# A change to a kernel

A Trainium2 kernel in raw Bass. Each change is traced through the code before it is run; then its result is given, and at the end why.

## The inputs

From the reference program:

~~~python
kernel_name = 'mk_adaln_d2_jaxref_r8_a68f01'
~~~

The reference program's inputs, by name, type and shape:

~~~text
L0_attn_embedded: float32 [1, 2048, 128]
L0_attn_Wq: float32 [128, 128]
L0_attn_bq: float32 [128]
L0_attn_Wk: float32 [128, 128]
L0_attn_bk: float32 [128]
L0_attn_Wv: float32 [128, 128]
L0_attn_bv: float32 [128]
L0_attn_gamma: float32 [128]
L0_attn_beta: float32 [128]
L0_ffn_ln1_w: float32 [128]
L0_ffn_ln2_w: float32 [128]
L0_ffn_wqkv: float32 [192, 128]
L0_ffn_wo: float32 [128, 128]
L0_ffn_gate_w: float32 [8, 128]
L0_ffn_w13: float32 [8, 512, 128]
L0_ffn_w2: float32 [8, 128, 256]
L0_c: float32 [1, 128]
L0_wmod: float32 [128, 768]
L1_attn_qw: float32 [128, 128]
L1_attn_kw: float32 [128, 128]
L1_attn_vw: float32 [128, 128]
L1_attn_ow: float32 [128, 128]
L1_ffn_wqkv: float32 [2, 128, 1536]
L1_ffn_q_scale: float32 [2, 64]
L1_ffn_k_scale: float32 [2, 64]
L1_ffn_wo: float32 [2, 512, 128]
L1_ffn_ln_g: float32 [2, 128]
L1_ffn_ln_b: float32 [2, 128]
L1_ffn_w1: float32 [2, 128, 682]
L1_ffn_b1: float32 [2, 682]
L1_ffn_w2: float32 [2, 341, 128]
L1_ffn_b2: float32 [2, 128]
L1_c: float32 [1, 128]
L1_wmod: float32 [128, 768]
~~~

## The kernel

This version passes the check below. Parts that the changes do not touch are left out, as marked.

~~~python
from contextlib import ExitStack
import concourse.bass as bass
from concourse import mybir
F32 = mybir.dt.float32
BF16 = mybir.dt.bfloat16
F32R = mybir.dt.float32r
I32 = mybir.dt.int32
ACT = mybir.ActivationFunctionType
ALU = mybir.AluOpType
AX = mybir.AxisListType
P = 128
S = 2048
NT = S // P
BANK = 512
NC = S // BANK
NH = 16
HD = P // NH
NPIECE = 3
HIGH = -4096
PROD = 4 * HD
# ... lines 21 to 27 stand in the diff
NPROBS = 3
VW = HD + 1
PART = S * NH // P
NE, FF = 8, 256
LH, LD = 8, 64
INNER = LH * LD
NPAIR = LH // 2
WINDOW = 64
KEYS = P + WINDOW
HID = int(P * 4 * 2 / 3)
LN_EPS = 1e-5
NEG = -1e30
def chunk(c):
    return slice(c * BANK, (c + 1) * BANK)
def bank(psum, n, wide=1):
    return psum[:, n * BANK:(n + wide) * BANK]
def load_inputs(nc, psum, x, x_T, ident, loads):
    with ExitStack() as ctx:
        x_tok = ctx.enter_context(nc.sbuf_tensor("x_tok", [P, NT, P], F32))
        turned = [bank(psum, c) for c in range(NC)]
        x_in = ctx.enter_context(nc.semaphore("x_in"))
        loaded = ctx.enter_context(nc.semaphore("loaded"))
        turned_full = ctx.enter_context(nc.semaphore("turned_full"))
        x_done = ctx.enter_context(nc.semaphore("x_done"))
        block = ctx.enter_context(nc.Block())
        here, there = loads[0::2], loads[1::2]
        @block.sync
        def _(sp):
            sp.dma_start(x_tok[:, :, :], x[0].rearrange("(t p) f -> p t f", p=P)).then_inc(x_in, 16)
            sp.dma_start(ident[0], ident[1]).then_inc(x_in, 16)
            for to, source in here:
                sp.dma_start(to, source).then_inc(loaded, 16)
            sp.wait_ge(loaded, 16 * len(loads))
        @block.scalar
        def _(act):
            for to, source in there:
                act.dma_start(to, source).then_inc(loaded, 16)
        @block.tensor
        def _(pe):
            pe.wait_ge(x_in, 32)
            for t in range(NT):
                m = nc.tensor.transpose(turned[t // 4][:, t % 4 * P:(t % 4 + 1) * P], x_tok[:, t, :], ident[0])
                if t % 4 == 3:
                    m.then_inc(turned_full, 1)
        @block.vector
        def _(dve):
            for c in range(NC):
                dve.wait_ge(turned_full, c + 1)
                nc.vector.tensor_copy(x_T[:, chunk(c)], turned[c][:, :]).then_inc(x_done, 1)
# ... lines 77 to 83 left out
        block = ctx.enter_context(nc.Block())
        @block.tensor
        def _(pe):
            for t in range(NT):
                m = nc.tensor.transpose(turned[t // 4][:, t % 4 * P:(t % 4 + 1) * P], x_T[:, t * P:(t + 1) * P], ident)
                if t % 4 == 3:
                    m.then_inc(turned_full, 1)
        @block.vector
        def _(dve):
            for c in range(NC):
                dve.wait_ge(turned_full, c + 1)
                nc.vector.tensor_copy(x_tok[:, 4 * c:4 * c + 4, :], turned[c][:, :].rearrange("p (t f) -> p t f", f=P)).then_inc(tok_done, 1)
        @block.sync
        def _(sp):
            for c in range(NC):
                sp.wait_ge(tok_done, c + 1)
                sp.dma_start(out[0, c * BANK:(c + 1) * BANK, :].rearrange("(t p) f -> p t f", p=P),
                             x_tok[:, 4 * c:4 * c + 4, :]).then_inc(stored, 16)
            sp.wait_ge(stored, 16 * NC)
# ... lines 103 to 112 left out
        block = ctx.enter_context(nc.Block())
        @block.scalar
        def _(act):
            for l, (c, _) in enumerate(layers):
                nc.scalar.activation(c_silu[:, l:l + 1], c, ACT.Silu).then_inc(silu_done, 1)
        @block.tensor
        def _(pe):
            for l, (_, wmod) in enumerate(layers):
                pe.wait_ge(silu_done, l + 1)
                for n in range(6):
                    m = nc.tensor.matmul(mod_ps[:, l, n // 3, n % 3:n % 3 + 1], wmod[:, n * P:(n + 1) * P],
                                         c_silu[:, l:l + 1], start=True, stop=True)
            m.then_inc(mod_full, 1)
# ... lines 126 to 139 left out
def norm(nc, psum, name, src_T, out_T, averages, eps, scale, shift=None, add_to=None):
    centred = shift is not None
    centring, mean_rows, first_rows = averages[:, 0:P], averages[:, P:P + 32], averages[:, 2 * P:3 * P]
    with ExitStack() as ctx:
        sb = lambda n, s: ctx.enter_context(nc.sbuf_tensor(f"{name}_{n}", s, F32))
# ... lines 145 to 149 left out
        sem = lambda n: ctx.enter_context(nc.semaphore(f"{name}_{n}"))
# ... lines 151 to 159 left out
        block = ctx.enter_context(nc.Block())
        @block.tensor
        def _(pe):
            if centred:
                for c in range(NC):
                    nc.tensor.matmul(less_mean[c], centring, src_T[:, chunk(c)], start=True, stop=True).then_inc(mean_off, 1)
            pe.wait_ge(square_done, NC)
            for c in range(NC):
                last = nc.tensor.matmul(var[32 * c:32 * c + 32, :], mean_rows, square[:, chunk(c)], start=True, stop=True)
            last.then_inc(var_full, 1)
            pe.wait_ge(inv_done, 1)
            for c in range(NC):
                rows = slice(32 * c, 32 * c + 32)
                nc.tensor.matmul(spread[c], first_rows[rows, :], inv[rows, :], start=True, stop=True).then_inc(spread_full, 1)
        @block.scalar
        def _(act):
            for c in range(NC):
                if centred:
                    act.wait_ge(mean_off, c + 1)
                nc.scalar.activation(square[:, chunk(c)], less_mean[c] if centred else src_T[:, chunk(c)], ACT.Square).then_inc(square_done, 1)
            act.wait_ge(eps_set, 1)
            act.wait_ge(var_full, 1)
            nc.scalar.activation(std[:, :], var, ACT.Sqrt, bias=eps_col[:, :]).then_inc(std_done, 1)
            if centred and add_to is None:
                for c in range(NC):
                    act.wait_ge(scaled_done, c + 1)
                    nc.scalar.activation(out_T[:, chunk(c)], scaled[:, chunk(c)], ACT.Identity, bias=shift)
# ... lines 187 to 204 left out
def project(nc, psum, name, h_T, wq, wk, wv, q_dram, k_dram, v_aug, bias=None, rope=None):
    NB = 3
    with ExitStack() as ctx:
        raw = [[bank(psum, 2 * b + n) for n in range(2)] for b in range(2)]
        v_ps = [bank(psum, 4 + b) for b in range(2)]
        sb = lambda n: ctx.enter_context(nc.sbuf_tensor(f"{name}_{n}", [P, NB, BANK], F32))
        full, turn = sb("full"), sb("turn")
        piece = ctx.enter_context(nc.sbuf_tensor(f"{name}_piece", [P, NB, 2, BANK], F32))
        sem = lambda n: ctx.enter_context(nc.semaphore(f"{name}_{n}"))
# ... lines 214 to 222 left out
        block = ctx.enter_context(nc.Block())
# ... lines 224 to 240 left out
        def _(dve):
# ... lines 242 to 247 left out
            for n, (c, i) in enumerate(work):
                to, ps = full[:, n % NB, :], raw[n % 2]
# ... lines 250 to 265 left out
            for c in range(NC):
                dve.wait_ge(v_full, c + 1)
                to = v_aug[:, 4 * c:4 * c + 4, :, 0:HD]
# ... lines 269 to 275 left out
        def _(pool):
            for n in range(len(work)):
                pool.wait_ge(high_done, n + 1)
                nc.gpsimd.tensor_tensor(piece[:, n % NB, 1, :], full[:, n % NB, :], piece[:, n % NB, 0, :], ALU.subtract).then_inc(low_done, 1)
        @block.sync
        def _(sp):
            for n, (c, i) in enumerate(work):
                sp.wait_ge(low_done, n + 1)
                to = k_dram[:, :, chunk(c)] if i else q_dram[:, c]
                sp.dma_start(to.rearrange("n p s -> p n s"),
                             piece[:, n % NB, :, :]).then_inc(stored[n % NB], 16)
            for b in range(NB):
                sp.wait_ge(stored[b], 16 * len(work[b::NB]))
def divide_by_sums(nc, psum, name, z_T, den, den_rows, x_T, ident, wo=None, gate=None):
    with ExitStack() as ctx:
# ... lines 291 to 294 left out
        sem = lambda n: ctx.enter_context(nc.semaphore(f"{name}_{n}"))
# ... lines 296 to 301 left out
        block = ctx.enter_context(nc.Block())
        @block.tensor
        def _(pe):
            pe.wait_ge(inv_done, 1)
            for part in range(S // PART):
                c, at = divmod(part * PART, BANK)
# ... lines 308 to 314 left out
            else:
                pe.wait_ge(z_done, NC)
# ... lines 317 to 321 left out
                pe.wait_ge(regroup_done, NC)
# ... lines 323 to 327 left out
        def _(dve):
# ... lines 329 to 337 left out
            for c in range(NC):
                dve.wait_ge(out_full, c + 1)
                if wo is not None:
                    nc.vector.scalar_tensor_tensor(x_T[:, chunk(c)], back[c], gate, x_T[:, chunk(c)], ALU.mult, ALU.add)
                else:
                    nc.vector.tensor_tensor(z_T[:, chunk(c)], x_T[:, chunk(c)], front[c], ALU.add)
class Plan:
# ... lines 345 to 353 stand in the diff
        tiles = [[(u, qt, pr, kc, i) for qt in range(4) for pr in range(2) for kc in range(c + 1 if causal else NC) for i in range(2)]
                 for u, (g, c) in enumerate(self.units)]
        self.stream = []
        self.turn_at = []
        self.done_at = []
        for u, mine in enumerate(tiles):
            for n, tile in enumerate(mine):
                if u > 0 and n == BEHIND:
                    self.turn_at.append(len(self.stream))
                    self.stream.append((u - 1,))
                self.stream.append(tile)
            self.done_at.append(len(self.stream))
# ... lines 366 to 371 stand in the diff
    def width(self, qt, c, kc):
        return (qt + 1) * P if self.causal and kc == c else BANK
    def from_column(self, u, kb):
        return max(0, kb - 4 * self.units[u][1]) * P if self.causal else 0
    def on_diagonal(self, u, kb):
        return kb // 4 == self.units[u][1]
def attention(nc, psum, name, causal, scale, q_dram, k_dram, v_aug, z_dram, z_T, den, x_T, ident, mask=None):
    plan = Plan(causal)
    units, steps, stream = plan.units, plan.steps, plan.stream
    NU, NS = len(units), len(steps)
# ... lines 382 to 388 stand in the diff
        neg_max = [sb(f"neg_max{b}", [P, 2, 8]) for b in range(2)]
# ... lines 390 to 410 stand in the diff
        neg_done = sem("neg_done")
        high_done = sem("high_done")
        low_done = sem("low_done")
        st_full = sem("st_full")
        st_free = sem("st_free")
# ... lines 416 to 419 left out
        QIN, KIN, MIN_, ZOUT = 16 * 4, 16 * 4, 16 * 2, 16 * 4
        diagonals = [s for s, (u, kb) in enumerate(steps) if plan.on_diagonal(u, kb)]
        diag_number = {s: n for n, s in enumerate(diagonals)}
        block = ctx.enter_context(nc.Block())
        @block.sync
        def _(sp):
            def set_ones(b):
                for i in range(2):
                    row = 64 * i + PROD
                    sp.dma_start(k_rows[b][row:row + 2, :, :].rearrange("n p s -> n (p s)"), ones[:, :]).then_inc(ones_in[b], 16)
            def zero_max(u):
# ... lines 431 to 442 stand in the diff
                    for a in range(2):
                        rows = slice(64 * i + 16 * a, 64 * i + 16 * a + 16)
                        piece = q_dram[a, c].rearrange("(g i d p) s -> g i d (p s)", g=NG, i=2, p=2)[g, i]
                        sp.dma_start(q_rows[u % NQ][rows, :, :].rearrange("r p s -> r (p s)"),
                                     piece.unsqueeze(0).to_broadcast([2, HD, 2 * BANK])).then_inc(q_in[u % NQ], 16)
            def put_max(u):
                sp.wait_ge(ring_free, plan.turn_at[u] + 1)
                for i in range(2):
                    row, at = 64 * i + PROD, i * 16
                    sp.dma_start(q_rows[u % NQ][row:row + 2, :, :].rearrange("o p (t q) -> o (p t) q", q=P),
                                 max_rows[u % 2][at:at + 16, :]).then_inc(m_in[u % NQ], 16)
# ... lines 454 to 457 left out
                    h = 4 * g + j
                    sp.dma_start(z_dram[h * (HD + 1):(h + 1) * (HD + 1), chunk(c)], z_sb[u % 2][32 * j:32 * j + HD + 1, :]).then_inc(z_out[u % 2], 16)
            load_k(0)
            sp.wait_ge(fill_set, 2)
# ... lines 462 to 467 stand in the diff
            for u, (g, c) in enumerate(units):
# ... lines 469 to 486 stand in the diff
            of_heads = z_dram.rearrange("(h r) s -> h r s", r=HD + 1)
            for n in range(4):
                some = slice(n * NH // 4, (n + 1) * NH // 4)
                sp.dma_start(z_T[n * P // 4:(n + 1) * P // 4, :], of_heads[some, 0:HD, :]).then_inc(z_in, 16)
# ... lines 491 to 493 left out
        def _(pool):
            for s, (u, kb) in enumerate(steps):
                if plan.on_diagonal(u, kb):
                    at = kb % 4 * P
                    for pr in range(2):
                        mine = probs[s % NPROBS][:, pr, :, at:at + P]
                        pool.wait_ge(st_free, 2 * s + pr + 1)
# ... lines 501 to 503 left out
                        else:
                            n = diag_number[s]
                            if n >= 2 and pr == 0:
                                pool.wait_ge(pv_done, diagonals[n - 2] + 1)
                            nc.gpsimd.affine_select(diag[n % 2][:, pr, :, :], mine, [[0, 2], [-1, P]], ALU.is_ge, 0.0, base=0,
                                                    channel_multiplier=1).then_inc(diag_done, 1)
        @block.vector
# ... lines 511 to 517 stand in the diff
                nc.vector.memset(one_only[:, HD:HD + 1], 1.0).then_inc(v_set, 1)
            def negate(u):
                dve.wait_ge(ring_free, plan.done_at[u])
                parts = units[u][1] + 1 if causal else NC
                nc.vector.tensor_reduce(neg_max[u % 2][:, :, :].rearrange("p i x -> p (i x)"), part_max[u % 2][:, :, 0:parts],
                                        AX.X, ALU.max, negate=True).then_inc(neg_done, 1)
# ... lines 524 to 530 left out
                                        ALU.subtract).then_inc(low_done, 1)
            for e, (u, *tile) in enumerate(stream):
                dve.wait_ge(ring_full, e + 1)
                if tile:
                    qt, pr, kc, i = tile
# ... lines 536 to 550 stand in the diff
                            negate(before)
                        if e == plan.done_at[before] + 1:
                            high(before)
                        if e == plan.done_at[before] + 2:
# ... lines 555 to 560 left out
        def _(act):
            for u in range(2):
                g, c = units[u]
                for i in range(2):
                    for a in range(2):
                        rows = slice(64 * i + 16 * a, 64 * i + 16 * a + 16)
# ... lines 567 to 571 left out
                for i in range(2):
                    row = 64 * i + PROD
                    act.dma_start(q_rows[u][row:row + 2, :, :].rearrange("n p s -> n (p s)"), zeros[:, :]).then_inc(zeros_in[u], 16)
            def take_z(u):
                act.wait_ge(pv_done, plan.first_step[u + 1])
                if u >= 2:
                    act.wait_ge(z_out[u % 2], ZOUT * (u // 2))
                nc.scalar.activation(z_sb[u % 2][:, :], z_ps[:, :], ACT.Copy).then_inc(z_free, 1)
            for s, (u, kb) in enumerate(steps):
                at = plan.from_column(u, kb)
                if s >= NPROBS:
# ... lines 583 to 629 stand in the diff
                u, kb = steps[s]
# ... lines 631 to 637 stand in the diff
                pe.wait_ge(st_free, 2 * s + 2)
                if plan.on_diagonal(u, kb):
                    pe.wait_ge(diag_done, 2 * diag_number[s] + 2)
                heads = [(j, 4 * units[u][0] + j, probs[s % NPROBS][:, j // 2, j % 2, :]) for j in range(4)]
                rows = lambda j: slice(32 * j, 32 * j + VW)
                middle = BANK if causal else min(BANK, max(0, kb - 4 * units[u][1]) * P)
                if middle < BANK:
                    for j, h, p in heads:
                        m = nc.tensor.matmul(z_ps[rows(j), middle:BANK], one_only[:, :], p[:, middle:BANK], start=first, stop=last,
                                             skip_group_check=True)
                if middle > at:
                    for j, h, p in heads:
                        m = nc.tensor.matmul(z_ps[rows(j), at:middle], v_aug[:, kb, h, :], p[:, at:middle], start=first, stop=last,
                                             skip_group_check=True)
                if not causal and plan.on_diagonal(u, kb):
                    n = diag_number[s] % 2
                    for j, h, p in heads:
# ... lines 655 to 679 stand in the diff
    with ExitStack() as ctx:
        sb = lambda n, d=F32: ctx.enter_context(nc.sbuf_tensor(f"route_{n}", [P, NT, NE], d))
        logits, is_top, order, taken, left = sb("logits"), sb("is_top"), sb("order"), [sb("first"), sb("second")], sb("left")
        share = sb("share")
        col = lambda n: ctx.enter_context(nc.sbuf_tensor(f"route_{n}", [P, NT], F32))
        top, best, gap, odds, total, w1, w2 = [col("top1"), col("top2")], col("best"), col("gap"), col("odds"), col("total"), col("w1"), col("w2")
# ... lines 686 to 688 left out
        logits_full = ctx.enter_context(nc.semaphore("logits_full"))
        rows_clear = ctx.enter_context(nc.semaphore("rows_clear"))
        step = ctx.enter_context(nc.semaphore("route_step"))
        gap_done = ctx.enter_context(nc.semaphore("gap_done"))
        odds_done = ctx.enter_context(nc.semaphore("odds_done"))
        pieces_done = ctx.enter_context(nc.semaphore("pieces_done"))
        rows_full = ctx.enter_context(nc.semaphore("rows_full"))
        wide = lambda a: a[:, :].unsqueeze(2).to_broadcast([P, NT, NE])
        block = ctx.enter_context(nc.Block())
        @block.tensor
        def _(pe):
            for t in range(NT):
                m = nc.tensor.matmul(logit_ps[:, t, :], h_T[:, t * P:(t + 1) * P], gate_w, start=True, stop=True)
            m.then_inc(logits_full, 1)
            pe.wait_ge(pieces_done, 1)
            for t in range(NT):
                m = nc.tensor.transpose(row_ps[t // 8][:, t % 8 * P:(t % 8 + 1) * P],
                                        pieces[:, t, :, :].rearrange("p n e -> p (n e)"), ident)
                if t % 8 == 7:
                    m.then_inc(rows_full, 1)
        @block.scalar
        def _(act):
            act.wait_ge(gap_done, 1)
            nc.scalar.activation(odds[:, :], gap[:, :], ACT.Exp).then_inc(odds_done, 1)
# ... lines 713 to 759 left out
def experts(nc, psum, h_T, w13, w2, w_rows, pick, y_T, x_T, gate):
    with ExitStack() as ctx:
        g_ps, u_ps, w_ps = ([bank(psum, 2 * n + b) for b in range(2)] for n in range(3))
        out_ps = bank(psum, 6)
        sb = lambda n, k: [ctx.enter_context(nc.sbuf_tensor(f"moe_{n}{b}", [P, BANK], F32)) for b in range(k)]
        silu, up, act_w = sb("silu", 2), sb("up", 2), sb("act_w", 4)
        total = sb("total", 1)[0]
        sem = lambda n: ctx.enter_context(nc.semaphore(f"moe_{n}"))
# ... lines 768 to 774 left out
        N = 2 * NE
        block = ctx.enter_context(nc.Block())
        @block.tensor
        def _(pe):
# ... lines 779 to 782 left out
            def body(c, some_before):
                at = bass.ds(c * BANK, BANK)
# ... lines 785 to 805 left out
        def _(act):
            def body(c):
                for n in range(N):
                    act.wait_ge(up_full, c * N + n + 1)
                    nc.scalar.activation(silu[n % 2][:, :], g_ps[n % 2][:, :], ACT.Silu).then_inc(silu_done, 1)
            with act.Fori(0, NC) as c:
                body(c)
# ... lines 813 to 835 left out
        block = ctx.enter_context(nc.Block())
        @block.vector
        def _(dve):
            nc.vector.tensor_copy(out_T[0:P // 2, :], src_T[0:P // 2, :])
        @block.scalar
        def _(act):
            nc.scalar.activation(out_T[P // 2:P, 1:S], src_T[P // 2:P, 0:S - 1], ACT.Copy)
        @block.gpsimd
        def _(pool):
            nc.gpsimd.memset(out_T[P // 2:P, 0:1], 0.0)
# ... lines 846 to 848 left out
def local_project(nc, psum, name, hs_T, w_in, w_v, tables, scales, pair_rows, pair_spread, q_T, k_T, v_tok, q_scale):
    with ExitStack() as ctx:
        sb = lambda n, s: ctx.enter_context(nc.sbuf_tensor(f"{name}_{n}", s, F32))
        sem = lambda n: ctx.enter_context(nc.semaphore(f"{name}_{n}"))
# ... lines 853 to 884 left out
        block = ctx.enter_context(nc.Block())
        items = [(c, n) for c in range(NC) for n in range(N)]
        @block.sync
        def _(sp):
            for c in range(NC):
                for i, w in ((0, 2), (1, 0)):
                    if c > 0:
                        sp.wait_ge(straight_done, (c - 1) * N + (i + 1) * NPAIR)
                    sp.dma_start(table[i][:, :, :], tables[:, w:w + 2, chunk(c)]).then_inc(table_in[i], 16)
# ... lines 894 to 992 left out
        def _(pool):
            for g, (c, n) in enumerate(items):
                m = n % NPAIR
                pool.wait_ge(swapped_done, g + 1)
                pool.wait_ge(straight_done, g + 1)
                if n < NPAIR and c > 0:
                    pool.wait_ge(k_done, (c - 1) * NPAIR + m + 1)
                to = k_turned[:, m, :] if n < NPAIR else q_T[:, 4 * c:4 * c + 4, m, :]
                tiles = lambda a: a if n < NPAIR else a.rearrange("p (t i) -> p t i", t=4)
                nc.gpsimd.tensor_tensor(to, tiles(straight[g % 2][:, :]), tiles(swapped[g % 2][:, :]), ALU.add).then_inc(turned, 1)
            pool.wait_ge(pad_set, 1)
def local_attend(nc, psum, name, q_T, k_T, v_tok, q_scale, w_out, bands, ident, ident_bf, x_T):
    with ExitStack() as ctx:
        sb = lambda n, s, d=F32: ctx.enter_context(nc.sbuf_tensor(f"{name}_{n}", s, d))
        sem = lambda n: ctx.enter_context(nc.semaphore(f"{name}_{n}"))
# ... lines 1008 to 1011 left out
        scale = [sb(f"scale{b}", [P, LH]) for b in range(2)]
# ... lines 1013 to 1016 left out
        probs = [sb(f"probs{b}", [P, LH, KEYS]) for b in range(2)]
# ... lines 1018 to 1040 left out
        block = ctx.enter_context(nc.Block())
# ... lines 1042 to 1073 left out
        def _(pool):
            def step(i, b, now, flip, put):
                if now:
                    t = i + 1
                    for u in range(2):
                        pool.wait_ge(inv_done, t * 2 + u + 1)
                        pool.wait_ge(exp_done, t * 2 + u + 1)
                        mine = probs[1 - b][:, heads_of(u), :]
                        nc.gpsimd.tensor_tensor(mine, mine, inv[1 - b][:, heads_of(u)].unsqueeze(2).to_broadcast([P, 4, KEYS]),
                                                ALU.mult).then_inc(share_done, 1)
            steps(pool, step)
# ... lines 1085 to 1183 left out
        def _(dve):
            def maxima(t, b, u):
                if u == 0:
                    after(dve, exp_done, (t - 1) * 2)
                    nc.vector.tensor_copy(scale[b][:, :].unsqueeze(1), q_scale[:, bass.ds(t, 1), :]).then_inc(scale_in, 1)
                dve.wait_ge(score_full, t * 2 + u + 1)
                for half in range(2):
                    nc.vector.tensor_reduce(neg_max[b][:, 4 * u + half:4 * u + half + 3:2],
                                            score[2 * half + u][:, 0:2 * KEYS].rearrange("p (h k) -> p h k", h=2),
                                            AX.X, ALU.max, negate=True).then_inc(max_done, 1)
                dve.wait_ge(scale_in, t + 1)
                dve.wait_ge(max_done, t * 4 + 2 * u + 2)
                nc.vector.tensor_tensor(bias[b][:, heads_of(u)], neg_max[b][:, heads_of(u)], scale[b][:, heads_of(u)], ALU.mult).then_inc(bias_done, 1)
# ... lines 1197 to 1200 left out
            def step(i, b, now, flip, put):
# ... lines 1202 to 1211 left out
                if put:
                    dve.wait_ge(out_full, i)
                    at = bass.ds((i - 1) * P, P)
                    nc.vector.tensor_tensor(x_T[:, at], x_T[:, at], out_ps[:, 0:P], ALU.add).then_inc(out_done, 1)
            steps(dve, step)
def feed_forward(nc, psum, name, u_T, w1, b1, w2, b2, x_T):
    parts = [min(P, HID - n * P) for n in range(-(-HID // P))]
    NP = len(parts)
    with ExitStack() as ctx:
# ... lines 1221 to 1223 left out
        sem = lambda n: ctx.enter_context(nc.semaphore(f"{name}_{n}"))
# ... lines 1225 to 1230 left out
        block = ctx.enter_context(nc.Block())
# ... lines 1232 to 1251 left out
        def _(act):
            for i, (c, n) in enumerate(work):
                act.wait_ge(up_full, i + 1)
                r = slice(0, parts[n])
                nc.scalar.activation(gelu[i % 2][r, :], g_ps[i % 2][r, :], ACT.Gelu, bias=b1[r, 1, n:n + 1]).then_inc(gelu_done, 1)
        @block.vector
        def _(dve):
            def add(c):
                dve.wait_ge(down_done, (c + 1) * NP)
                nc.vector.scalar_tensor_tensor(x_T[:, chunk(c)], out_ps[c % 2][:, :], b2, x_T[:, chunk(c)], ALU.add, ALU.add).then_inc(out_done, 1)
# ... lines 1262 to 1270 left out
def clear_semaphores(nc, first):
    last = max(nc.released_uncleared_semaphores)
    with nc.Block() as block:
        @block.gpsimd
        def _(pool):
            pool.sem_clear(range(first, last + 1))
def forward(nc, a, out):
    with ExitStack() as ctx:
        sb = lambda n, s, d=F32: ctx.enter_context(nc.sbuf_tensor(n, s, d))
        x_T, h_T, u_T = (sb(n, [P, S])[:, :] for n in ("x_T", "h_T", "u_T"))
        psum = ctx.enter_context(nc.psum_tensor("psum", [P, 8 * BANK], F32))
        q_dram = nc.dram_tensor("q_pieces", [2, NC, P, BANK], F32, kind="Internal").ap()
        k_dram = nc.dram_tensor("k_pieces", [2, P, S], F32, kind="Internal").ap()
        z_dram = nc.dram_tensor("z_heads", [NH * (HD + 1), S], F32, kind="Internal").ap()
        def held(scope, *names):
            return {n: scope.enter_context(nc.sbuf_tensor(f"{n}_sb", list(a[n].shape), a[n].dtype)) for n in names}
        full = lambda t: t[tuple(slice(None) for _ in t.shape)]
        early = held(ctx, "averages", "masks", "cols")
# ... lines 1289 to 1303 stand in the diff
            @block.scalar
            def _(act):
                for n, b in late.items():
                    act.dma_start(full(b), a[n]).then_inc(late_in, 16)
        w0, w1, w2 = early["w_attn0"], early["w_attn1"], early["w_attn2"]
# ... lines 1309 to 1324 left out
        with ExitStack() as rope:
            angle = rope.enter_context(nc.sbuf_tensor("rope_sb", [P, 2, S], F32))
            rope_in = rope.enter_context(nc.semaphore("rope_in"))
            with nc.Block() as block:
                @block.sync
                def _(sp):
                    sp.dma_start(angle[:, :, :], a["rope"]).then_inc(rope_in, 16)
                    sp.wait_ge(rope_in, 16)
# ... lines 1333 to 1338 left out
        with nc.Block() as block:
            @block.sync
            def _(sp):
                sp.wait_ge(late_in, 16 * len(late))
        w_rows = moe.enter_context(nc.sbuf_tensor("w_rows", [P, S], BF16))[:, :]
        router(nc, psum, u_T, full(late["gate_w"]), full(late["rank"]), ident_bf, w_rows)
# ... lines 1345 to 1350 stand in the diff
        divide_by_sums(nc, psum, "com2", z_T, den, den_rows, x_T, ident, w2[:, 3, :], gate_of(1, 0))
# ... lines 1352 to 1367 stand in the diff
                normed = ffn.enter_context(nc.sbuf_tensor(f"ffn{l}_T", [P, S], F32))[:, :]
                norm(nc, psum, f"lnf{l}", u_T, normed, averages, LN_EPS, cols[f"lg{l}"], cols[f"lb{l}"])
                feed_forward(nc, psum, f"ff{l}", normed, late["w_up"][:, l, :], late["b_up"][:, l], late["w_down"][:, l], cols[f"b2{l}"], h_T)
        with ExitStack() as last:
            with nc.Block() as block:
                @block.vector
                def _(dve):
                    nc.vector.scalar_tensor_tensor(x_T, h_T, gate_of(1, 1), x_T, ALU.mult, ALU.add)
# ... lines 1376 to 1381 left out
def constants():
# ... lines 1383 to 1395 left out
    pick = np.zeros((P, NE, P), bf16)
# ... lines 1397 to 1404 left out
    bands = np.stack([np.where(seen & (j >= 0), 0.0, NEG), np.where(seen, 0.0, NEG)])
    bands = np.stack([np.roll(bands, P, axis=2), bands])
# ... lines 1407 to 1420 left out
    scale = (base[None, :].astype(np.float64) ** power[:, None]).astype(f32)
    scale = np.concatenate([scale, scale], axis=1).T
    tables = np.stack([cos * scale, sin * scale, cos / scale, sin / scale], axis=1).astype(f32)
    c["tables"] = np.ascontiguousarray(np.tile(tables, (2, 1, 1)))
    return c
def layout(np, i):
# ... lines 1427 to 1430 left out
    rows = row_order()
# ... lines 1432 to 1458 left out
    for l in range(2):
        for n, s in enumerate((i["L1_ffn_q_scale"][l], i["L1_ffn_k_scale"][l])):
            one[f"scale{l}{2 * n}"] = np.tile(s, 2)
            one[f"scale{l}{2 * n + 1}"] = np.tile(s.reshape(2, -1)[::-1].reshape(-1), 2)
# ... lines 1463 to 1478 left out
~~~

## The check

Each version is built for the chip and then run in the instruction-level simulator with its race detector on. The run must end, and the outputs must be finite and agree with the reference within bounds. A version can fail by a data race, a semaphore race, a deadlock, NaN or inf, wrong values, a read of memory that it has not written, or a refusal by the build. The simulator fills memory that was never written with NaN and refuses most reads of bytes that still belong to an earlier tile.

## Change 1, to the kernel above

~~~diff
--- before.py
+++ after.py
@@ -21,7 +21,8 @@
 ROWS = PROD + 2
 NG = 4
 NQ = 4
-NRING = 3
+NSLOT = 7
+NK = 3
 BEHIND = 6
 SPARE = 10
 WARM = 256
@@ -345,9 +346,15 @@
     def __init__(self, causal):
         self.causal = causal
         if causal:
-            self.units = [(g, c) for g in range(NG) for c in (range(NC) if g % 2 == 0 else reversed(range(NC)))]
+            self.units = [(g if c % 2 else NG - 1 - g, c) for c in reversed(range(NC)) for g in range(NG)]
         else:
             self.units = [(g, c) for g in range(NG) for c in range(NC)]
+        self.k_loads = []
+        self.k_load_of = []
+        for g, c in self.units:
+            if not self.k_loads or self.k_loads[-1] != g:
+                self.k_loads.append(g)
+            self.k_load_of.append(len(self.k_loads) - 1)
         self.blocks = [4 * (c + 1) if causal else NT for g, c in self.units]
         self.steps = [(u, kb) for u in range(len(self.units)) for kb in range(self.blocks[u])]
         self.first_step = [sum(self.blocks[:u]) for u in range(len(self.units) + 1)]
@@ -366,6 +373,21 @@
         self.turn_at.append(len(self.stream))
         self.stream.append((len(tiles) - 1,))
         self.begun_at = [next(e for e, item in enumerate(self.stream) if item[0] == u and len(item) > 1) for u in range(len(tiles))]
+        self.owners = []
+        self.slot_of = {}
+        done = self.take_maxima(0, self.issued_by(0, 0))
+        for n, (u, kb) in enumerate(self.steps):
+            for pr in range(2):
+                for i in range(2):
+                    self.take(("scores", n, pr, i))
+                done = self.take_maxima(done, self.issued_by(u, (kb + (pr + 1) / 2) / self.blocks[u]))
+    def take(self, owner):
+        self.slot_of[owner] = len(self.owners)
+        self.owners.append(owner)
+    def take_maxima(self, done, count):
+        for e in range(done, count):
+            self.take(("maxima", e))
+        return max(done, count)
     def issued_by(self, u, share):
         at = [min(len(self.stream), t + 1 + SPARE) for t in self.turn_at] + [len(self.stream)]
         return at[u] + round((at[u + 1] - at[u]) * share)
@@ -382,7 +404,7 @@
     with ExitStack() as ctx:
         sb = lambda n, s, d=F32: ctx.enter_context(nc.sbuf_tensor(f"{name}_{n}", s, d))
         sem = lambda n: ctx.enter_context(nc.semaphore(f"{name}_{n}"))
-        k_rows = [sb(f"k_rows{b}", [P, 2, S]) for b in range(2)]
+        k_rows = [sb(f"k_rows{b}", [P, 2, S]) for b in range(NK)]
         q_rows = [sb(f"q_rows{b}", [P, 2, BANK]) for b in range(NQ)]
         probs = [sb(f"probs{b}", [P, 2, 2, BANK]) for b in range(NPROBS)]
         part_max = [sb(f"part_max{b}", [P, 16, 4]) for b in range(2)]
@@ -390,21 +412,19 @@
         max_pieces = [sb(f"max_pieces{b}", [P, 2, 2, 8]) for b in range(2)]
         max_rows = [sb(f"max_rows{b}", [32, P]) for b in range(2)]
         z_sb = [sb(f"z_sb{b}", [P, BANK]) for b in range(2)]
-        masked = [sb(f"masked{b}", [P, BANK], BF16) for b in range(NRING)] if causal else None
+        masked = [sb(f"masked{b}", [P, BANK], BF16) for b in range(4)] if causal else None
         diag = None if causal else [sb(f"diag{b}", [P, 2, 2, P]) for b in range(2)]
         one_only = None if causal else sb("one_only", [P, VW])
         ones, zeros = sb("ones", [16, BANK]), sb("zeros", [16, P])
-        st = [bank(psum, 2 * pr, 2).rearrange("p (i q) -> p i q", i=2) for pr in range(2)]
-        ring = [bank(psum, 4 + b) for b in range(NRING)]
-        z_ps = bank(psum, 7)
-        k_in = [sem(f"k_in{b}") for b in range(2)]
+        slot = lambda owner: plan.slot_of[owner] % NSLOT
+        z_ps = bank(psum, NSLOT)
+        k_in = [sem(f"k_in{b}") for b in range(NK)]
         q_in = [sem(f"q_in{b}") for b in range(NQ)]
         m_in = [sem(f"m_in{b}") for b in range(NQ)]
         z_out = [sem(f"z_out{b}") for b in range(2)]
         fill_set = sem("fill_set")
-        ones_in = [sem(f"ones_in{b}") for b in range(2)]
+        ones_in = [sem(f"ones_in{b}") for b in range(NK)]
         zeros_in = [sem(f"zeros_in{b}") for b in range(NQ)]
-        z_clear = sem("z_clear")
         v_set = sem("v_set")
         ring_full = sem("ring_full")
         ring_free = sem("ring_free")
@@ -431,12 +451,13 @@
                 for i in range(2):
                     row = 64 * i + PROD
                     sp.dma_start(q_rows[u % NQ][row:row + 2, :, :].rearrange("n p s -> n (p s)"), zeros[:, :]).then_inc(zeros_in[u % NQ], 16)
-            def load_k(g):
+            def load_k(n):
+                g, b = plan.k_loads[n], n % NK
                 for i in range(2):
                     for a in range(2):
                         rows = slice(64 * i + 16 * a, 64 * i + 16 * a + 16)
-                        sp.dma_start(k_rows[g % 2][rows, :, :].rearrange("r p s -> r (p s)"),
-                                     k_dram.rearrange("n (g i d p) s -> g i n d (p s)", g=NG, i=2, p=2)[g, i]).then_inc(k_in[g % 2], 16)
+                        sp.dma_start(k_rows[b][rows, :, :].rearrange("r p s -> r (p s)"),
+                                     k_dram.rearrange("n (g i d p) s -> g i n d (p s)", g=NG, i=2, p=2)[g, i]).then_inc(k_in[b], 16)
             def load_q(u):
                 g, c = units[u]
                 for i in range(2):
@@ -462,6 +483,8 @@
             set_ones(0)
             load_q(2)
             zero_max(2)
+            load_k(1)
+            set_ones(1)
             put_max(0)
             load_q(3)
             zero_max(3)
@@ -469,18 +492,19 @@
                 if u + 1 < NU:
                     put_max(u + 1)
                 if u == 0:
-                    load_k(1)
-                    set_ones(1)
+                    load_k(2)
+                    set_ones(2)
                 if u > 0:
                     store_z(u - 1)
-                last_of_group = u + 1 == NU or units[u + 1][0] != g
-                if u + NQ < NU or (last_of_group and g + 2 < NG):
+                n = plan.k_load_of[u]
+                more_k = (u + 1 == NU or plan.k_load_of[u + 1] != n) and n + NK < len(plan.k_loads)
+                if u + NQ < NU or more_k:
                     sp.wait_ge(st_full, 2 * plan.first_step[u + 1])
                 if u + NQ < NU:
                     zero_max(u + NQ)
                     load_q(u + NQ)
-                if last_of_group and g + 2 < NG:
-                    load_k(g + 2)
+                if more_k:
+                    load_k(n + NK)
             store_z(NU - 1)
             for b in range(2):
                 sp.wait_ge(z_out[b], ZOUT * (NU // 2))
@@ -511,7 +535,6 @@
         def _(dve):
             nc.vector.memset(zeros[:, :], 0.0).then_inc(fill_set, 1)
             nc.vector.memset(ones[:, :], 1.0).then_inc(fill_set, 1)
-            nc.vector.memset(z_ps[:, :], 0.0).then_inc(z_clear, 1)
             nc.vector.memset(v_aug[:, :, :, HD:HD + 1], 1.0).then_inc(v_set, 1)
             if not causal:
                 nc.vector.memset(one_only[:, 0:HD], 0.0).then_inc(v_set, 1)
@@ -536,15 +559,18 @@
                     c = units[u][1]
                     w = plan.width(qt, c, kc)
                     column = part_max[u % 2][:, (2 * i + pr) * 4 + qt, kc:kc + 1]
+                    tile = bank(psum, slot(("maxima", e)))
                     if causal and kc == c:
-                        nc.vector.tensor_tensor_reduce(masked[e % NRING][:, 0:w], ring[e % NRING][:, 0:w], mask[:, BANK - w:BANK], 1.0, NEG,
+                        if e >= 4:
+                            dve.wait_ge(ring_free, e - 3)
+                        nc.vector.tensor_tensor_reduce(masked[e % 4][:, 0:w], tile[:, 0:w], mask[:, BANK - w:BANK], 1.0, NEG,
                                                        ALU.add, ALU.max, column).then_inc(ring_free, 1)
                     else:
-                        nc.vector.tensor_reduce(column, ring[e % NRING][:, 0:w], AX.X, ALU.max).then_inc(ring_free, 1)
+                        nc.vector.tensor_reduce(column, tile[:, 0:w], AX.X, ALU.max).then_inc(ring_free, 1)
                 else:
                     if u >= 2:
                         dve.wait_ge(m_in[(u - 2) % NQ], MIN_ * ((u - 2) // NQ + 1))
-                    nc.vector.tensor_copy(max_rows[u % 2][:, :], ring[e % NRING][0:32, 0:P]).then_inc(ring_free, 1)
+                    nc.vector.tensor_copy(max_rows[u % 2][:, :], bank(psum, slot(("maxima", e)))[0:32, 0:P]).then_inc(ring_free, 1)
                 for before in range(NU):
                     if before < NU - 1:
                         if e == plan.done_at[before]:
@@ -583,47 +609,61 @@
                     act.wait_ge(pv_done, s - NPROBS + 1)
                 for pr in range(2):
                     act.wait_ge(st_full, 2 * s + pr + 1)
-                    nc.scalar.activation(probs[s % NPROBS][:, pr, :, at:BANK], st[pr][:, :, at:BANK], ACT.Exp, scale=scale).then_inc(st_free, 1)
+                    mine, a, b = probs[s % NPROBS], slot(("scores", s, pr, 0)), slot(("scores", s, pr, 1))
+                    if b == a + 1:
+                        both = bank(psum, a, 2).rearrange("p (i q) -> p i q", i=2)
+                        nc.scalar.activation(mine[:, pr, :, at:BANK], both[:, :, at:BANK], ACT.Exp, scale=scale).then_inc(st_free, 1)
+                    else:
+                        nc.scalar.activation(mine[:, pr, 0, at:BANK], bank(psum, a)[:, at:BANK], ACT.Exp, scale=scale)
+                        nc.scalar.activation(mine[:, pr, 1, at:BANK], bank(psum, b)[:, at:BANK], ACT.Exp, scale=scale).then_inc(st_free, 1)
                     if pr == 0 and u > 0 and kb == 2:
                         take_z(u - 1)
             take_z(NU - 1)
         @block.tensor
         def _(pe):
             issued = [0]
+            def slot_is_free(n):
+                if n >= 0:
+                    kind, *which = plan.owners[n]
+                    if kind == "maxima":
+                        pe.wait_ge(ring_free, which[0] + 1)
+                    else:
+                        pe.wait_ge(st_free, 2 * which[0] + which[1] + 1)
             def maxima(count):
                 for e in range(issued[0], count):
                     u, *tile = stream[e]
+                    n = plan.slot_of[("maxima", e)]
+                    to = bank(psum, n % NSLOT)
                     if tile:
                         qt, pr, kc, i = tile
                         g, c = units[u]
+                        b = plan.k_load_of[u] % NK
                         if e == plan.begun_at[u]:
                             pe.wait_ge(q_in[u % NQ], QIN * (u // NQ + 1))
                             pe.wait_ge(zeros_in[u % NQ], 32 * (u // NQ + 1))
-                            if u == 0 or units[u - 1][0] != g:
-                                pe.wait_ge(k_in[g % 2], KIN * (g // 2 + 1))
-                                pe.wait_ge(ones_in[g % 2], 32)
-                        if e >= NRING:
-                            pe.wait_ge(ring_free, e - NRING + 1)
+                            pe.wait_ge(k_in[b], KIN * (plan.k_load_of[u] // NK + 1))
+                            pe.wait_ge(ones_in[b], 32)
+                        slot_is_free(n - NSLOT)
                         w = plan.width(qt, c, kc)
                         rows = slice(64 * i, 64 * i + ROWS)
-                        nc.tensor.matmul(ring[e % NRING][:, 0:w], q_rows[u % NQ][rows, pr, qt * P:(qt + 1) * P].bitcast(F32R),
-                                         k_rows[g % 2][rows, pr, kc * BANK:kc * BANK + w].bitcast(F32R), start=True, stop=True,
+                        nc.tensor.matmul(to[:, 0:w], q_rows[u % NQ][rows, pr, qt * P:(qt + 1) * P].bitcast(F32R),
+                                         k_rows[b][rows, pr, kc * BANK:kc * BANK + w].bitcast(F32R), start=True, stop=True,
                                          skip_group_check=True).then_inc(ring_full, 1)
                     else:
                         pe.wait_ge(low_done, u + 1)
-                        pe.wait_ge(ring_free, e - NRING + 1)
-                        nc.tensor.transpose(ring[e % NRING][0:32, 0:P], max_pieces[u % 2][:, :, :, :].rearrange("p i n x -> p (i n x)"),
+                        slot_is_free(n - NSLOT)
+                        nc.tensor.transpose(to[0:32, 0:P], max_pieces[u % 2][:, :, :, :].rearrange("p i n x -> p (i n x)"),
                                             ident).then_inc(ring_full, 1)
                 issued[0] = max(issued[0], count)
             def scores(s, pr):
                 u, kb = steps[s]
-                g, c = units[u]
+                b = plan.k_load_of[u] % NK
                 at = plan.from_column(u, kb)
-                if s > 0:
-                    pe.wait_ge(st_free, 2 * (s - 1) + pr + 1)
                 for i in range(2):
+                    n = plan.slot_of[("scores", s, pr, i)]
+                    slot_is_free(n - NSLOT)
                     rows = slice(64 * i, 64 * i + ROWS)
-                    m = nc.tensor.matmul(st[pr][:, i, at:BANK], k_rows[g % 2][rows, pr, kb * P:(kb + 1) * P].bitcast(F32R),
+                    m = nc.tensor.matmul(bank(psum, n % NSLOT)[:, at:BANK], k_rows[b][rows, pr, kb * P:(kb + 1) * P].bitcast(F32R),
                                          q_rows[u % NQ][rows, pr, at:BANK].bitcast(F32R), start=True, stop=True, skip_group_check=True)
                 m.then_inc(st_full, 1)
             def products(s):
@@ -631,7 +671,6 @@
                 at = plan.from_column(u, kb)
                 first, last = kb == 0, kb == plan.blocks[u] - 1
                 if s == 0:
-                    pe.wait_ge(z_clear, 1)
                     pe.wait_ge(v_set, 1 if causal else 3)
                 if first and u > 0:
                     pe.wait_ge(z_free, u)
@@ -655,25 +694,29 @@
                         m = nc.tensor.matmul(z_ps[32 * j:32 * j + HD, middle:middle + P], v_aug[:, kb, h, 0:HD], diag[n][:, j // 2, j % 2, :],
                                              start=False, stop=last, skip_group_check=True)
                 m.then_inc(pv_done, 1)
-            def warm():
-                nc.tensor.matmul(st[1][:, 0, 0:WARM], ident, x_T[:, 0:WARM], start=True, stop=True, skip_group_check=True)
-            first = plan.issued_by(0, 0)
-            for count in range(2, first + 1, 2):
+            def keep_busy(n):
+                at = n % 2 * WARM
+                nc.tensor.matmul(z_ps[:, at:at + WARM], ident, x_T[:, 0:WARM], start=True, stop=True, skip_group_check=True)
+            opening = plan.issued_by(0, 0)
+            for count in range(2, opening + 1, 2):
                 maxima(count)
-                if count > first - 14:
-                    warm()
-            maxima(first)
-            for n in range(10):
-                warm()
+                if count > opening - 10:
+                    keep_busy(count // 2)
+            maxima(opening)
+            for n in range(3):
+                keep_busy(n)
             for s, (u, kb) in enumerate(steps):
                 if kb == 0:
                     pe.wait_ge(m_in[u % NQ], MIN_ * (u // NQ + 1))
                 scores(s, 0)
+                maxima(plan.issued_by(u, (kb + 0.5) / plan.blocks[u]))
                 scores(s, 1)
-                maxima(plan.issued_by(u, (kb + 0.5) / plan.blocks[u]))
+                maxima(plan.issued_by(u, (kb + 1) / plan.blocks[u]))
                 if s >= 2:
                     products(s - 2)
-                maxima(plan.issued_by(u, (kb + 1) / plan.blocks[u]))
+                else:
+                    for n in range(3):
+                        keep_busy(n)
             products(NS - 2)
             products(NS - 1)
 def router(nc, psum, h_T, gate_w, rank, ident, w_rows):
@@ -1289,15 +1332,22 @@
         mod = sb("mod", [P, 2, 2, 3])
         gated = sb("gated", [P, 2])
         ident = sb("ident_sb", [P, P])[:, :]
-        late = held(ctx, "w_in", "w_v", "w_out", "pair_rows", "pair_spread", "bands", "w_up", "b_up", "w_down")
+        weights = sb("weights", [P, 6 * 1024])
+        late = held(ctx, "pair_rows", "pair_spread", "bands", "w_up", "b_up", "w_down")
         attend = ctx.enter_context(ExitStack())
         z_T = u_T
         v_aug = attend.enter_context(nc.sbuf_tensor("v_aug", [P, NT, NH, VW], F32))
         den = attend.enter_context(nc.sbuf_tensor("den", [P, PART], F32))[:, :]
         early.update(held(attend, "den_rows", "mask_max", "wmods", "cs", "w_attn0", "bv0", "w_attn1", "w_attn2"))
         moe = ctx.enter_context(ExitStack())
-        late.update(held(moe, "gate_w", "rank", "pick", "w13", "w2"))
+        late.update(held(moe, "gate_w", "rank", "pick"))
+        late["w13"] = weights[:, 0:4096].rearrange("p (e f) -> p e f", e=NE)
+        late["w2"] = weights[:, 4096:6144].rearrange("p (e n h) -> p e n h", e=NE, n=2)
+        local = {"w_in": weights[:, 0:4096].rearrange("p (l a m o) -> p l a m o", l=2, a=4, m=NPAIR),
+                 "w_v": weights[:, 4096:5120].rearrange("p (l d) -> p l d", l=2),
+                 "w_out": weights[:, 5120:6144].rearrange("p (l m o) -> p l m o", l=2, m=NPAIR)}
         late_in = ctx.enter_context(nc.semaphore("late_in"))
+        local_in = ctx.enter_context(nc.semaphore("local_in"))
         first_sem = nc.free_semaphores[0]
         load_inputs(nc, psum, a["x"], x_T, (ident, a["ident"]), [(full(b), a[n]) for n, b in early.items()])
         with nc.Block() as block:
@@ -1345,6 +1395,11 @@
         experts(nc, psum, u_T, late["w13"], late["w2"], w_rows, late["pick"], h_T, x_T, gate_of(0, 1))
         moe.close()
         clear_semaphores(nc, first_sem)
+        with nc.Block() as block:
+            @block.scalar
+            def _(act):
+                for n, b in local.items():
+                    act.dma_start(full(b), a[n]).then_inc(local_in, 16)
         norm(nc, psum, "ln1a", x_T, h_T, averages, LN_EPS, scale_of(1, 0), shift_of(1, 0))
         project(nc, psum, "proj2", h_T, w2[:, 0, :], w2[:, 1, :], w2[:, 2, :], q_dram, k_dram, v_aug)
         attention(nc, psum, "att2", True, P ** -0.5, q_dram, k_dram, v_aug, z_dram, z_T, den, x_T, ident, mask_max)
@@ -1352,16 +1407,20 @@
         norm(nc, psum, "ln1b", x_T, h_T, averages, LN_EPS, scale_of(1, 1), shift_of(1, 1))
         attend.close()
         clear_semaphores(nc, first_sem)
+        with nc.Block() as block:
+            @block.sync
+            def _(sp):
+                sp.wait_ge(local_in, 16 * len(local))
         for l in range(2):
             shift_tokens(nc, f"shift{l}a", h_T, u_T)
-            with ExitStack() as local:
-                hold = lambda n, s: local.enter_context(nc.sbuf_tensor(f"local{l}_{n}", s, F32))
+            with ExitStack() as layer:
+                hold = lambda n, s: layer.enter_context(nc.sbuf_tensor(f"local{l}_{n}", s, F32))
                 q_local, k_local = hold("q_T", [P, NT, NPAIR, P]), hold("k_T", [P, NPAIR, WINDOW + S])
                 v_local, q_scale = hold("v_tok", [P, 1 + NT, INNER]), hold("q_scale", [P, NT, LH])
-                local_project(nc, psum, f"lproj{l}", u_T, late["w_in"][:, l], late["w_v"][:, l, :], a["tables"],
+                local_project(nc, psum, f"lproj{l}", u_T, local["w_in"][:, l], local["w_v"][:, l, :], a["tables"],
                               [cols[f"scale{l}{n}"] for n in range(4)], full(late["pair_rows"]), full(late["pair_spread"]),
                               q_local, k_local, v_local, q_scale)
-                local_attend(nc, psum, f"latt{l}", q_local, k_local, v_local, q_scale, late["w_out"][:, l],
+                local_attend(nc, psum, f"latt{l}", q_local, k_local, v_local, q_scale, local["w_out"][:, l],
                              [[late["bands"][:, half, i] for i in range(2)] for half in range(2)], ident, ident_bf, h_T)
             shift_tokens(nc, f"shift{l}b", h_T, u_T)
             with ExitStack() as ffn:
~~~

### Trace

1. Hunks in order:
 - Constants: `NRING` goes; `NSLOT = 7` and `NK = 3` arrive.
 - `Plan`: the causal unit order changes; `k_loads` and `k_load_of` are added, then `owners`, `slot_of`, `take` and `take_maxima`.
 - `attention` buffers: three `k_rows`, four `masked`; PSUM banks 0-6 become shared slots and bank 7 is `z_ps`; `k_in` and `ones_in` have three entries each; `z_clear` goes.
 - Sync: `load_k(n)` takes a load number; `load_k(1)` moves before `put_max(0)`, `load_k(2)` sits at u == 0, later loads follow `more_k`.
 - Vector: the memset of `z_ps` goes; tiles come from slots; there is a new wait for `masked`.
 - Scalar: the exp may split over two banks.
 - Tensor: `slot_is_free`, new `k_in` waits, `keep_busy` into `z_ps`, maxima between the two halves of the scores.
 - `forward`: one `weights` buffer serves w13/w2 and later the local weights; `local_in` is new.

2. Does the slot order in `Plan` match the order in which PE issues? `Plan` takes `issued_by(0, 0)` maxima, then per step scores pr 0, maxima to `kb + 0.5`, scores pr 1, maxima to `kb + 1`. PE runs `scores(s, 0)`, `maxima(... (kb + 0.5) ...)`, `scores(s, 1)`, `maxima(... (kb + 1) ...)`. The expressions give equal numbers. Owner n waits for owner n-7: `ring_free` at e+1 or `st_free` at 2s+pr+1, both increasing in queue order. The reuse guard is right.

3. Can the slots themselves lock PE and ACT? ACT at step s waits `pv_done` at s - 2, so `products(s - 3)`, issued at PE step s - 1. `take_z(u)` at kb == 2 of unit u+1 needs the last products of unit u, issued one PE step earlier. The products at kb == 0 need `z_free` and are issued after scores whose slots ACT frees without them. No cycle there.

4. Split exp: a pair with slots 6 and 0 gives two activations, and only the second increments `st_free`. PE then reuses slot 6 on that count. The Trainium skill, on the PSUM page, states that the ScalarE queue is strict FIFO, and its TensorE page repeats that ACT is strict FIFO. The count follows the second activation's completion, and the first stands ahead of it in that queue. How the race detector treats the unsignalled first one is not printed; a modest risk remains.

5. `z_ps` without its memset: `take_z` reads all 128 rows and 512 columns, while products write nine rows per quadrant. `keep_busy` writes `z_ps[:, at:at + WARM]` with at 0 or 256; n = 0, 1, 2 cover both halves on all rows, with finite values, before `products(0)` at s == 2. Products open with `start=True` at kb == 0, so the stale data is overwritten where it matters. Closed.

6. `masked[e % 4]`: the wait `ring_free >= e - 3` means the items through e - 4 are complete, any previous writer of that buffer among them. Closed.

7. `weights`: 6144 fp32 columns, 24 KiB. w13 takes 4096 and w2 2048; w_in 2·4·4·128 = 4096, w_v 1024, w_out 1024. `late_in` waits for `16 * len(late)` and each entry has one DMA, so the count agrees. The local loads start after the experts' block, and `local_in` is allocated before `first_sem`, then waited on before `local_project`. Space: the noncausal attention loses 24 KiB of separate weights and gains 16 KiB. The causal one gains 17 KiB after `moe` has closed. Neither is tight against what passed.

8. K loads, noncausal first. Units run g = 0 for u 0-3, g = 1 for u 4-7, and so on. Loads are [0, 1, 2, 3]. Load 1 is queued before `put_max(0)`; load 2 at u == 0, first needed by unit 8. Load 3 reuses buffer 0 after `st_full` covers unit 3; the maxima of unit 3 precede its scores on PE. Nothing is stuck.

9. K loads, causal. Units: c = 3 with g 0, 1, 2, 3; then c = 2 with g 3, 2, 1, 0; and so on. So `k_load_of` begins 0, 1, 2, 3, 3, 2-again as load 4. Unit 2 needs load 2, in buffer 2. Is load 2 issued before something that needs unit 2? Stream positions: each c = 3 unit has 4·2·4·2 = 64 tiles. Unit 0 is e 0-63. Unit 1 starts at 64, with turn item (0,) at 70, and ends at 128. Unit 2 starts at 129; its tiles 129-134 precede turn item (1,) at `n == BEHIND`, so `turn_at[1]` = 135.

10. Sync up to the loop: `load_k(0)`, ..., `load_k(1)`, `set_ones(1)`, `put_max(0)`, `load_q(3)`, `zero_max(3)`. `put_max(0)` waits `ring_free >= 71`, which needs unit 1 tiles 64-69 and load 1; that is why load 1 stands before it. This passes.

11. Loop at u == 0: first `if u + 1 < NU: put_max(u + 1)`, which runs `sp.wait_ge(ring_free, plan.turn_at[u] + 1)` with u = 1, so 136. Only after it come `load_k(2)` and `set_ones(2)`.

12. PE: the opening reaches `issued_by(0, 0)` = 70 + 1 + 10 = 81. Unit 0 carries maxima from 81 to 135 + 11 = 146 over 16 steps. After kb = 11 the count is 81 + round(65·12/16) = 130, so e = 129 is issued there at latest. It equals `begun_at[2]`, so PE runs `pe.wait_ge(k_in[b], ...)` with b = 2 and 64, then `ones_in[2]`.

13. Who raises `k_in[2]`? Only `load_k` increments `k_in`, and load 2 is the first into buffer 2. It stands behind the wait for 136. DVE raises `ring_free` once per item in order, and item 129 needs `ring_full` from PE; so `ring_free` stops at 129. Does the Scalar queue load K? Its printed DMAs fill `q_rows`, and its few left-out lines sit inside the Q loops. SP waits on DVE, DVE on PE, PE on SP.

14. Would slack break the cycle? PE is in order and blocks at e = 129; later scores cannot raise `ring_free`. The cycle is independent of timing. The same ordering is harmless in the noncausal call, since unit 2 there uses load 0.

15. Ranking: the noncausal attention traces clean apart from the detector question in step 4; the causal one stops on every schedule in its first unit. Forecast: a hang, with SP in `put_max(1)` and PE on `k_in[2]`.

Verdict before the run: it deadlocks (chance of passing: 4 in 100).

### Result

The version deadlocked.

~~~text
DeadlockException: Deadlock detected!
simulate(): machine quiescent with 27 timeline(s) still parked — deadlock:
  core 0 I-11153: parked on SemWait { wait: SyncWait { sync_type: semaphore, id: 230, ant_name: Some("att1_ring_free"), wait_mode: sem_ge_imm, wait_value: Some(136), wait_reg: None }, receive_overhead_ns: 0 }
  core 0 I-11419: parked on SemWait { wait: SyncWait { sync_type: semaphore, id: 235, ant_name: Some("att1_st_free"), wait_mode: sem_ge_imm, wait_value: Some(25), wait_reg: None }, receive_overhead_ns: 35 }
  core 0 I-11976: parked on SemWait { wait: SyncWait { sync_type: semaphore, id: 229, ant_name: Some("att1_ring_full"), wait_mode: sem_ge_imm, wait_value: Some(130), wait_reg: None }, receive_overhead_ns: 7 }
[cut]
~~~

## Trying a fix

Steps 11 to 13 found it: att1_ring_free at 136 is SP in put_max(1), att1_ring_full at 130 is Vector at item 129, and att1_st_free at 25 is Pool's first causal diagonal. PE's k_in[2] line is cut. Load 2 must precede put_max(1).

~~~diff
--- before.py
+++ after.py
@@ -490,9 +490,9 @@
             zero_max(3)
             for u, (g, c) in enumerate(units):
-                if u + 1 < NU:
-                    put_max(u + 1)
                 if u == 0:
                     load_k(2)
                     set_ones(2)
+                if u + 1 < NU:
+                    put_max(u + 1)
                 if u > 0:
                     store_z(u - 1)
~~~

Load 2 now waits for nothing behind item 129, so PE can reach turn item 135. Later causal loads hold too: the load for unit u + 2 is queued by the end of iteration u - 1, before put_max(u + 1), through load 12. Counts and space stay the same. The remaining risk is a fault hidden later in the causal call, in the split exp, or in the reused weights buffer. Chance of passing: 82 in 100.

The patched version passed the check.

The run confirms that the reordering ends the deadlock and that no further fault shows on any output. It cures the cycle, adds no wait and keeps the whole change; load 2 is merely queued before `put_max(1)` instead of after it. The pass does not prove each hunk alone, and the patched version was not run on a chip.

## Why change 1 failed

The deciding rule comes from the code: a queue stopped at a wait cannot issue the DMA that would satisfy it. In the kernel before the change, units 0 to 3 all used g = 0, so a `load_k(1)` queued after `put_max(1)` was harmless. The new causal order needs a third K buffer at unit 2. The messages shown do not include PE's wait on `k_in[2]`; that link follows from the printed code, and the three waits shown fit it. A chip would hang too (not run).

The trace in hindsight. Steps 11 to 13 decided it, and their positions recount.

Step 7 is false in one phrase: "The causal one gains 17 KiB after `moe` has closed". There are two causal calls: att2 does stand after `moe.close()`, but only the causal order needs load 2 at unit 2, so the call that deadlocked, att1, is causal too, and its call is not printed after that close. "Neither is tight" rested on no total.

Step 13 guessed at the left-out Scalar lines; the pass of the patched version fits that reading. Step 4's split activation stands unchanged in the patched version, so the detector accepts it; that says nothing about a chip. The runs showed no second fault.

To carry over. When a change reorders work units so that a new buffer is needed earlier, check on the issuing queue that its load stands ahead of every wait that cannot be met until an item that needs that buffer has run, whether the count includes that item or the work it counts is queued behind it.
